# Macaron block: routed expert layer, attention, routed expert layer

A Trainium2 kernel in raw Bass, and a series of changes to it. Each change is traced through the code, then its result is given.

The kernel runs two layers of routed experts with an attention layer between them, over four sequences, as eight units of one layer and one sequence each. Every engine walks the same Python range of ticks, and tables such as `begin`, `pick`, `att`, `route0` and `route1` decide the tick on which each step enters its engine's queue. Semaphores order work across engines; a tick fixes only the order within one queue. Routing, counting and attention share the PSUM bank `ps_a` in turns found from the sorted list `turns`, while expert tiles rotate through three `up_ps` and `h_s` slots and two `down_ps` banks. Rows reach the experts by indirect scatter into `x_rows` and transposing loads, and return by stores to `y_rows` and indirect gathers.

## The inputs

The reference program's inputs, by name, type and shape:

~~~text
L0_attn_x: float32 [4, 512, 128]
L0_attn_Wqkv: float32 [128, 384]
L0_attn_bqkv: float32 [384]
L0_attn_Wout: float32 [128, 128]
L0_attn_bout: float32 [128]
L0_ffn_W_router: float32 [128, 8]
L0_ffn_b_router: float32 [8]
L0_ffn_W1: float32 [8, 128, 512]
L0_ffn_b1: float32 [8, 512]
L0_ffn_W2: float32 [8, 512, 128]
L0_ffn_b2: float32 [8, 128]
~~~

## The kernel

This version passes the check below. Parts that the changes do not touch are left out, as marked.

~~~python
from contextlib import ExitStack
import concourse.bass as bass
from concourse import mybir
P = 128
F32 = mybir.dt.float32
F16 = mybir.dt.float16
I32 = mybir.dt.int32
ALU = mybir.AluOpType
ACT = mybir.ActivationFunctionType
AX_X = mybir.AxisListType.X
EPS = 1e-5
W1_SCALE = 16.0
W2_SCALE = 64.0
HALVED = 0.5 / (W1_SCALE * W2_SCALE)
FAR = -3.0e38
UNITS = [(layer, (b,)) for layer in range(2) for b in range(4)]
def macaron(nc, x, w_qkv, b_qkv, w_out, b_out, w_router, b_router, w1, b1, w2, b2, out):
    BATCH, SEQ, D = x.shape
    E, _, FF = w1.shape
    CH = FF // P
    TB = SEQ // P
    NT = BATCH * TB
    LAYERS = 2
    GROUP = TB * D
    AHEAD = 2
    HALF = E // 2
    assert D == P
    U = len(UNITS)
    more = [(2 * SEQ * len(bs) - E) // P for _, bs in UNITS]
    tiles = [E + m for m in more]
    first = [sum(tiles[:u]) for u in range(U + 1)]
    MAXM = max(more)
    MAXT = max(tiles)
    KMAX = max(len(bs) for _, bs in UNITS) * TB
    unit_of = {(l, b): u for u, (l, bs) in enumerate(UNITS) for b in bs}
    units_in = [sum(l == k for l, _ in UNITS) for k in range(LAYERS)]
    ROUTE_CLOSE = dict(stats=0, var=1, root=2, scale=3, norm=4, hi=6, turn=6, xT=7, lo=7, logits=8, copy=9)
    ROUTE_WIDE = dict(stats=0, var=1, root=1, scale=3, norm=3, hi=5, turn=7, xT=8, lo=7, logits=13, copy=15)
    PICK_CLOSE = dict(one=0, two=1, mask=2, count=3, place=4, slots=5, names=6, scatter=6)
    PICK_WIDE = dict(one=0, two=2, mask=4, count=7, place=9, slots=11, names=12, scatter=12)
    ATT = dict(first=0, second=2, stats=4, var=5, root=5, scale=7, norm=7, bias=9, turn=11, xT=12, kv=14, v=15, query=16,
               kxv=17, q=17, qq=18, kk=18, rk=20, inverse=22, sums=24, rq=26, weight=28, project=30, out=33)
    CLOSE = 2
    ROUTE_LEN, PICK_LEN, ATT_LEN = 16, 12, 36
    route0 = {0: 0, 1: 16, 2: 30, 3: 49}
    pick = {0: 10, 1: 26, 2: 46, 3: 65}
    fold_at = {(0, 0): 9, (0, 1): 9, (0, 2): 14, (0, 3): 14, (1, 0): 15, (1, 1): 15, (1, 2): 16, (1, 3): 23}
    up_hi_at = {(0, 0): 11, (0, 1): 12, (0, 2): 13, (0, 3): 14, (1, 0): 15, (1, 1): 16, (1, 2): 17, (1, 3): 24}
    down_hi_at = {(0, 0): 16, (0, 1): 17, (0, 2): 18, (0, 3): 19, (1, 0): 22, (1, 1): 23, (1, 2): 24, (1, 3): 25}
    up_lo_at = {(0, 0): 17, (0, 1): 17, (0, 2): 18, (0, 3): 18, (1, 0): 21, (1, 1): 21, (1, 2): 22, (1, 3): 24}
    down_lo_at = {(0, 0): 19, (0, 1): 19, (0, 2): 20, (0, 3): 20, (1, 0): 23, (1, 1): 24, (1, 2): 25, (1, 3): 25}
    begin = {0: 30}
    for u in range(1, U):
        begin[u] = begin[u - 1] + 2 * tiles[u - 1]
    GAP = 20
    att = {}
    for u, (l, bs) in enumerate(UNITS):
        for n, b in enumerate(bs):
            if l == 0:
                att[b] = max(begin[u] + 2 * tiles[u] + 4 + GAP + 14 * n, att[b - 1] + 14 if b else 0)
    route1 = {b: att[b] + ATT_LEN for b in range(BATCH)}
    for u in range(units_in[0], U):
        pick[u] = route1[UNITS[u][1][-1]] + ROUTE_LEN
        late = pick[u] + PICK_LEN + 2 - begin[u]
        if late > 0:
            for k in range(u, U):
                begin[k] += late + late % 2
    def close(i, a, b):
        return a if i < CLOSE else b
    turns = sorted([(route0[b] + close(b, ROUTE_CLOSE, ROUTE_WIDE)[k], close(b, ROUTE_CLOSE, ROUTE_WIDE)[e] + route0[b], k, b)
                    for b in range(BATCH) for k, e in (("turn", "xT"), ("logits", "copy"))]
                   + [(route1[b] + ROUTE_WIDE[k], route1[b] + ROUTE_WIDE[e], k, BATCH + b)
                      for b in range(BATCH) for k, e in (("turn", "xT"), ("logits", "copy"))]
                   + [(pick[u] + close(u, PICK_CLOSE, PICK_WIDE)["count"], pick[u] + close(u, PICK_CLOSE, PICK_WIDE)["place"], "count", u)
                      for u in range(U)]
                   + [(att[b] + ATT[k], att[b] + ATT[e], "att_" + k, b) for b in range(BATCH) for k, e in (("turn", "xT"), ("query", "qq"))])
    assert all(p[1] < n[0] or p[2:] == ("turn", n[3]) for p, n in zip(turns, turns[1:])), turns
    in_bank_before = {n[2:]: p[2:] for p, n in zip(turns, turns[1:])}
    spread = max(pick[u] for u in range(U)) + 8
    final = {}
    for u in range(units_in[0], U):
        for n, b in enumerate(UNITS[u][1]):
            final[b] = max(begin[u] + 2 * tiles[u] + 4 + GAP + 8 * n, spread + 2, final[b - 1] + 5 if b else 0)
    share0 = pick[units_in[0] - 1] + PICK_LEN
    share1 = spread
    TICKS = max(final.values()) + 8
    up_at = {begin[u] + 2 * j: (u, j) for u in range(U) for j in range(tiles[u])}
    down_at = {begin[u] + 2 * j + 2 * AHEAD + 1: (u, j) for u in range(U) for j in range(tiles[u])}
    names_at = {begin[us[0]] + 2 * E: us for us in ((0, 1), (2, 3), (4,), (5,), (6,), (7,))}
    def due(n, starts, k):
        return [i for i, t in starts.items() if n - t == k]
    def route_due(n, step, late=0):
        return ([(0, b) for b in range(BATCH) if n == route0[b] + close(b, ROUTE_CLOSE, ROUTE_WIDE)[step] + late]
                + [(1, b) for b in range(BATCH) if n == route1[b] + ROUTE_WIDE[step] + late])
    def pick_due(n, step):
        return [u for u in range(U) if n == pick[u] + close(u, PICK_CLOSE, PICK_WIDE)[step]]
    def att_due(n, step, late=0):
        return due(n, att, ATT[step] + late)
    x_v = x.rearrange("b (p j) d -> b p j d", j=TB)
    out_v = out.rearrange("b (p j) d -> b p j d", j=TB)
    ROOMS = 2
    room_tiles = [max(tiles[u] for u in range(U) if u % ROOMS == r) for r in range(ROOMS)]
    x_rows = [nc.dram_tensor(f"x_rows{r}", (room_tiles[r] * P, 2 * D), F16, kind="Internal").ap() for r in range(ROOMS)]
    y_rows = [nc.dram_tensor(f"y_rows{u}", (tiles[u] * P, D), F32, kind="Internal").ap() for u in range(U)]
    with ExitStack() as ctx:
        def sb(name, shape, dt=F32):
            return ctx.enter_context(nc.sbuf_tensor(name, shape, dt))
        def sem(name):
            return ctx.enter_context(nc.semaphore(name))
        bank = [ctx.enter_context(nc.psum_tensor(f"bank{i}", [P, 512], F32)) for i in range(8)]
# ... lines 111 to 146 left out
        sq = sb("sq", [P, R4])
        root = sb("root", [P, R4])
        rstd = sb("rstd", [P, R4])
        shift = sb("shift", [P, R4])
# ... lines 151 to 176 left out
        wgt = sb("wgt", [P, LAYERS, 2, NT])
        xT = [sb(f"xT{i}", [P, 2, MAXT * P], F16) for i in range(3)]
        h_s = sb("h_s", [P, 3, 2, FF], F16)
        y_sb = [sb(f"y_sb{i}", [P, MAXT, D]) for i in range(2)]
# ... lines 181 to 191 left out
        a_shift = sb("a_shift", [P, NT])
        assert E * FF >= 8 * GROUP and E * CH * D >= 2 * BATCH * GROUP
        w1_room = w1_raw[:, :, :].rearrange("p e f -> p (e f)")
        w2_room = w2_raw[:, :, :, :].rearrange("p e c d -> p (e c d)")
# ... lines 196 to 237 left out
        r_pre = sem("r_pre")
        r_base = sem("r_base")
        r_slot = sem("r_slot")
        r_eid = sem("r_eid")
        r_ex = sem("r_ex")
        s_done = [sem(f"s_done{u}") for u in range(U)]
        CHUNK = 5
        x_ld = [[sem(f"x_ld{i}_{c}") for c in range((MAXT + CHUNK - 1) // CHUNK)] for i in range(3)]
        e_up = sem("e_up")
        e_hi = sem("e_hi")
        e_lo = sem("e_lo")
        e_down = sem("e_down")
        e_y = sem("e_y")
# ... lines 251 to 266 left out
        a_rk = sem("a_rk")
        a_qe = sem("a_qe")
        a_p = sem("a_p")
        a_sum = sem("a_sum")
# ... lines 271 to 276 left out
        def order(l, b):
            return l * BATCH + b
        def cols(l, b):
            return slice(order(l, b) * TB, order(l, b) * TB + TB)
        def span(u):
            bs = UNITS[u][1]
            return slice(bs[0] * TB, (bs[-1] + 1) * TB)
        def chunks(u):
            return [(k, min(k + CHUNK, tiles[u])) for k in range(0, tiles[u], CHUNK)]
        def stores(u):
            return (tiles[u] + 1) // 2
        fold_ps = (up_ps[0], up_ps[1], up_ps[2], down_ps[0], down_ps[1], ps_b, ps_c, ps_b)
        block = ctx.enter_context(nc.Block())
        @block.sync
        def _(sp):
            def row(ap):
                return ap.rearrange("(a n) -> a n", a=1)
            def load_x(b):
                sp.dma_start(res[:, b * TB:(b + 1) * TB, :], x_v[b]).then_inc(x_in[b], 16)
            def load_b1_rows(g):
                es = slice(g * HALF * P, (g + 1) * HALF * P)
                sp.wait_ge(w1_lo, CH * (g + 1))
                sp.wait_ge(b1_lo, 1)
                for h in range(2):
                    for c in range(CH):
                        sp.dma_start(w1_s[h][c][0:1, es], b1_s[h][c:c + 1, es]).then_inc(b1_row[g], 16)
            def load_down(g):
                ks = slice(g * HALF * CH, (g + 1) * HALF * CH)
                sp.dma_start(w2_raw[:, g * HALF:(g + 1) * HALF, :, :].rearrange("p e c d -> p (e c) d"),
                             w2.rearrange("e (c p) d -> p (e c) d", p=P)[:, ks, :]).then_inc(w2_in[g], 16)
            def load_blank(r):
                sp.dma_start(x_rows[r].rearrange("(p j) d -> p j d", p=P),
                             nought[:, :].unsqueeze(1).to_broadcast((P, room_tiles[r], 2 * D))).then_inc(x_blank[r], 16)
# ... lines 310 to 329 left out
            def load_sorted(u):
                sp.wait_ge(s_done[u], 16 * 2 * TB * len(UNITS[u][1]))
                if u >= 3:
                    sp.wait_ge(e_up, first[u - 2])
                for c, (k, m) in enumerate(chunks(u)):
                    sp.dma_start_transpose(xT[u % 3][:, :, k * P:m * P], x_rows[u % ROOMS][k * P:m * P, :]).then_inc(x_ld[u % 3][c], 16)
            def store_rows(u, k, m):
                sp.wait_ge(e_y, first[u] + m)
                sp.dma_start(y_rows[u][k * P:m * P, :].rearrange("(j p) d -> p j d", p=P), y_sb[u % 2][:, k:m, :]).then_inc(y_st[u], 16)
            def store_out(b):
                sp.wait_ge(c_done, order(1, b) + 1)
                sp.dma_start(out_v[b], res[:, b * TB:(b + 1) * TB, :]).then_inc(out_st, 16)
            for n in range(TICKS):
                for u in due(n, begin, -9):
                    load_sorted(u)
                    if u == 0:
# ... lines 346 to 349 left out
                if n in down_at:
                    u, j = down_at[n]
                    if j % 2 or j == tiles[u] - 1:
                        store_rows(u, j - j % 2, j + 1)
                for b in due(n, final, 5):
                    store_out(b)
            sp.wait_ge(out_st, 16 * BATCH)
        @block.gpsimd
        def _(pool):
# ... lines 359 to 395 left out
            def split_biases():
                pool.wait_ge(consts, 22)
                pool.wait_ge(b1_in, 16)
                g.tensor_scalar(b1_raw[:, :], b1_raw[:, :], W1_SCALE, None, ALU.mult).then_inc(b1_hi, 1)
                pool.wait_ge(b1_hi, 1)
                g.tensor_copy(b1_s[0][:, :], b1_raw[:, :]).then_inc(b1_hi, 1)
                pool.wait_ge(b1_hi, 2)
                g.tensor_tensor(b1_s[1][:, :], b1_raw[:, :], b1_s[0][:, :], ALU.subtract).then_inc(b1_lo, 1)
                pool.wait_ge(b2_in, 32)
                pool.wait_ge(b1_lo, 1)
                g.tensor_scalar(b2_raw[0:33, :], b2_raw[0:33, :], 16.0, None, ALU.mult).then_inc(b2_hi, 1)
                pool.wait_ge(b2_hi, 1)
                g.tensor_copy(b2_s[0:33, :], b2_raw[0:33, :]).then_inc(b2_hi, 1)
                pool.wait_ge(b2_hi, 2)
                g.tensor_tensor(b2_s[32:33, :], b2_raw[32:33, :], b2_s[32:33, :], ALU.subtract).then_inc(b2_ok, 1)
                pool.wait_ge(b2_ok, 1)
            def carry_one():
                pool.wait_ge(w1_fold, 2 * CH)
                g.memset(a_xn[:, :, :, 0:1], 1.0).then_inc(a_one, 1)
            def scatter(u):
                l, bs = UNITS[u]
                pool.wait_ge(r_lo, order(l, bs[-1]) + 1)
                pool.wait_ge(r_slot, u + 1)
                if u < ROOMS:
                    pool.wait_ge(x_blank[u], 16)
                else:
                    for c in range(len(chunks(u - ROOMS))):
                        pool.wait_ge(x_ld[(u - ROOMS) % 3][c], 16 * ((u - ROOMS) // 3 + 1))
                for t in range(bs[0] * TB, (bs[-1] + 1) * TB):
                    for c in range(2):
                        g.indirect_dma_start(x_rows[u % ROOMS], bass.IndirectOffsetOnAxis(ap=slot_i[:, l, c, t:t + 1], axis=0),
                                             x_s[:, t, :, :].rearrange("p h d -> p (h d)"), None,
                                             bounds_check=tiles[u] * P - 1, oob_is_err=False).then_inc(s_done[u], 16)
            def gather(u):
                l, bs = UNITS[u]
                pool.wait_ge(y_st[u], 16 * stores(u))
                for b in bs:
                    if l:
                        pool.wait_ge(c_done, order(0, b) + 1)
                    else:
                        pool.wait_ge(w2_lo, 2 * CH)
                    for t in range(TB):
                        for c in range(2):
                            g.indirect_dma_start(back[:, b, c, t, :], None, y_rows[u],
                                                 bass.IndirectOffsetOnAxis(ap=slot_i[:, l, c, b * TB + t:b * TB + t + 1], axis=0)
                                                 ).then_inc(c_got[b], 16)
            split_biases()
            for n in range(TICKS):
                for u in pick_due(n, "scatter"):
                    scatter(u)
                    if u == 1:
                        carry_one()
                for u in range(U):
                    if n == begin[u] + 2 * tiles[u] + 5:
                        gather(u)
        @block.scalar
        def _(act):
            s = nc.scalar
            def load_up(g):
                es = slice(g * HALF, (g + 1) * HALF)
                s.dma_start(w1_raw[:, es, :], w1[es].rearrange("e d f -> d e f")).then_inc(w1_in[g], 16)
            def weight_up_hi(g, c):
                es = slice(g * HALF, (g + 1) * HALF)
                k = g * CH + c
                act.wait_ge(w1_fold, k + 1)
                s.activation(w1_s[0][c][:, :].rearrange("p (e f) -> p e f", e=E)[:, es, :],
                             fold_ps[k][:, :].rearrange("p (e f) -> p e f", e=HALF), ACT.Copy, scale=W1_SCALE).then_inc(w1_hi, 1)
            def weight_down_hi(g, c):
                if c == 0:
                    act.wait_ge(w2_in[g], 16)
                es = slice(g * HALF, (g + 1) * HALF)
                s.activation(w2_s[c][:, :].rearrange("p (e h d) -> p e h d", e=E, h=2)[:, es, 0, :], w2_raw[:, es, c, :],
                             ACT.Copy, scale=W2_SCALE).then_inc(w2_hi, 1)
            def route_root(l, b):
                act.wait_ge(r_var, order(l, b) + 1)
                s.activation(root[:, cols(l, b)], sq[:, cols(l, b)], ACT.Sqrt).then_inc(r_dev, 1)
            def route_norm(l, b, t):
                i = order(l, b)
                if t == 0:
                    act.wait_ge(r_s, i + 1)
                    if i >= 2:
                        act.wait_ge(r_T, i - 1)
                        act.wait_ge(r_lo, i - 1)
                for k in (t, t + 1):
                    r = s.activation(xn[:, i % 2, k, 1:D], res[:, b * TB + k, 1:D], ACT.Identity,
                                     scale=rstd[:, i * TB + k:i * TB + k + 1], bias=shift[:, i * TB + k:i * TB + k + 1])
                if t:
                    r.then_inc(r_xn, 1)
            def route_hi(l, b):
                i = order(l, b)
                act.wait_ge(r_xn, i + 1)
                if i == 0:
                    act.wait_ge(consts, 3)
                if l:
                    act.wait_ge(s_done[unit_of[(0, b)]], 16 * 2 * TB * len(UNITS[unit_of[(0, b)]][1]))
                s.activation(x_s[:, b * TB:(b + 1) * TB, 0, :], xn[:, i % 2, :, :], ACT.Copy).then_inc(r_hi, 1)
            def route_xT(l, b):
                i = order(l, b)
                act.wait_ge(r_T, i + 1)
                if i >= 2:
                    act.wait_ge(r_lg, i - 1)
                s.activation(xnT[:, i % 2, :], ps_a[:, :], ACT.Copy).then_inc(r_xT, 1)
            def shares(l):
                act.wait_ge(r_dlt, sum(units_in[:l + 1]))
                s.activation(ex[:, l, :], dlt[:, l, :], ACT.Exp).then_inc(r_ex, 1)
            def hidden(u, j):
                q = first[u] + j
                act.wait_ge(e_up, q + 1)
                if q >= 3:
                    act.wait_ge(e_down, q - 2)
                s.activation(h_s[:, q % 3, 0, :], up_ps[q % 3][:, :], ACT.Relu).then_inc(e_hi, 1)
            def att_root(b):
                act.wait_ge(a_var, b + 1)
                s.activation(a_root[:, 0, b * TB:(b + 1) * TB], a_sq[:, 0, b * TB:(b + 1) * TB], ACT.Sqrt).then_inc(a_dev, 1)
# ... lines 510 to 522 left out
            def att_xT(b):
                act.wait_ge(a_T, b + 1)
                if b >= 2:
                    act.wait_ge(a_q, b - 1)
                s.activation(a_xT[:, b % 2, :], ps_a[:, :], ACT.Copy).then_inc(a_xTc, 1)
            def att_v(b, h):
                act.wait_ge(a_kvm, 2 * b + h + 1)
                if b >= 2:
                    act.wait_ge(a_kxv, 2 * (b - 2) + h + 1)
                s.activation(v_sb[:, b % 2, 2 * h:2 * h + 2, :],
                             (ps_b, ps_c)[h][:, :].rearrange("p (t n) -> p t n", t=2)[:, :, D:2 * D], ACT.Copy).then_inc(a_v, 1)
            def att_kk(b, h):
                if b >= 2:
                    act.wait_ge(a_kk, 2 * b - 2)
                for t in (2 * h, 2 * h + 1):
                    act.wait_ge(a_kxv, 2 * b + h + 1)
                    r = s.activation(k_sq[:, (b % 2) * TB + t, :], (ps_b, ps_c)[h][:, (t % 2) * 2 * D:(t % 2) * 2 * D + D], ACT.Square,
                                     accum_out=a_sq[:, 1, b * TB + t:b * TB + t + 1])
                r.then_inc(a_kk, 1)
            def att_rk(b):
                act.wait_ge(a_kk, 2 * b + 2)
                s.activation(a_root[:, 1, b * TB:(b + 1) * TB], a_sq[:, 1, b * TB:(b + 1) * TB], ACT.Sqrt).then_inc(a_rk, 1)
            def att_q(b):
                act.wait_ge(a_q, b + 1)
                if b >= 2:
                    act.wait_ge(a_y, b - 1)
                s.activation(q32[:, b % 2, :], ps_a[:, :], ACT.Copy).then_inc(a_qe, 1)
            def att_qq(b):
                s.activation(q_sq[:, b % 2, :], ps_a[:, :], ACT.Square).then_inc(a_qe, 1)
            def att_rq(b):
                act.wait_ge(a_sum, b + 1)
                s.activation(a_root[:, 2, b * TB:(b + 1) * TB], ps_b[:, 0:TB], ACT.Sqrt).then_inc(a_rq, 1)
            load_up(0)
            load_up(1)
            for n in range(TICKS):
                for l, b in route_due(n, "root"):
                    route_root(l, b)
                for h in range(2):
                    for l, b in route_due(n, "norm", h):
                        route_norm(l, b, 2 * h)
                for l, b in route_due(n, "hi"):
                    route_hi(l, b)
                for l, b in route_due(n, "xT"):
                    route_xT(l, b)
                for g, c in due(n, up_hi_at, 0):
                    weight_up_hi(g, c)
                for g, c in due(n, down_hi_at, 0):
                    weight_down_hi(g, c)
                for b in att_due(n, "root"):
                    att_root(b)
                for h in range(2):
                    for b in att_due(n, "norm", h):
                        att_norm(b, 2 * h)
                for b in att_due(n, "xT"):
                    att_xT(b)
                for h in range(2):
                    for b in att_due(n, "v", h):
                        att_v(b, h)
                for b in att_due(n, "q"):
                    att_q(b)
                for b in att_due(n, "qq"):
                    att_qq(b)
                for h in range(2):
                    for b in att_due(n, "kk", h):
                        att_kk(b, h)
                for b in att_due(n, "rk"):
                    att_rk(b)
                for b in att_due(n, "rq"):
                    att_rq(b)
                if n == share0:
                    shares(0)
                if n == share1:
                    shares(1)
# ... lines 596 to 598 left out
        def _(dve):
            v = nc.vector
            count = [0]
            def link(ins):
                count[0] += 1
                ins.then_inc(chain, 1)
                dve.wait_ge(chain, count[0])
            def fold_router():
                dve.wait_ge(wr_in, 32)
                v.tensor_tensor(wr[:, :], wr[:, :], wr_top[:, :], ALU.subtract).then_inc(wr_ok, 1)
            def fold_qkv():
                dve.wait_ge(qkv_in, 32)
                v.tensor_tensor(wqkv[:, :], wqkv[:, :], wqkv_top[:, :], ALU.subtract).then_inc(qkv_less, 1)
            def weight_up_lo(g, c):
                es = slice(g * HALF, (g + 1) * HALF)
                k = g * CH + c
                dve.wait_ge(w1_hi, k + 1)
                hi, lo = (w1_s[h][c][:, :].rearrange("p (e f) -> p e f", e=E)[:, es, :] for h in range(2))
                v.scalar_tensor_tensor(out=lo, in0=fold_ps[k][:, :].rearrange("p (e f) -> p e f", e=HALF), scalar=W1_SCALE, in1=hi,
                                       op0=ALU.mult, op1=ALU.subtract).then_inc(w1_lo, 1)
            def weight_down_lo(g, c):
                es = slice(g * HALF, (g + 1) * HALF)
                dve.wait_ge(w2_hi, g * CH + c + 1)
                hi, lo = (w2_s[c][:, :].rearrange("p (e h d) -> p e h d", e=E, h=2)[:, es, h, :] for h in range(2))
                v.scalar_tensor_tensor(out=lo, in0=w2_raw[:, es, c, :], scalar=W2_SCALE, in1=hi,
                                       op0=ALU.mult, op1=ALU.subtract).then_inc(w2_lo, 1)
            def route_stats(l, b):
                if l == 0:
                    dve.wait_ge(x_in[b], 16)
                i = order(l, b)
                for t in range(TB):
                    r = v.bn_stats(stats[:, i * TB + t, :], res[:, b * TB + t, :])
                link(r)
            def route_var(l, b):
                i = order(l, b)
                for t in range(TB):
                    r = v.bn_aggr(mv[:, i * TB + t, :], stats[:, i * TB + t, :])
                link(r)
                v.tensor_scalar(sq[:, cols(l, b)], mv[:, cols(l, b), 1], EPS, None, ALU.add).then_inc(r_var, 1)
            def route_scale(l, b):
                c = cols(l, b)
                dve.wait_ge(r_dev, order(l, b) + 1)
                link(v.reciprocal(rstd[:, c], root[:, c]))
                v.scalar_tensor_tensor(out=shift[:, c], in0=mv[:, c, 0], scalar=-1.0, in1=rstd[:, c],
                                       op0=ALU.mult, op1=ALU.mult).then_inc(r_s, 1)
            def route_lo(l, b):
                i = order(l, b)
                tt = slice(b * TB, (b + 1) * TB)
                if i == 0:
                    dve.wait_ge(consts, 3)
                dve.wait_ge(r_hi, i + 1)
                v.tensor_tensor(x_s[:, tt, 1, :], xn[:, i % 2, :, :], x_s[:, tt, 0, :], ALU.subtract).then_inc(r_lo, 1)
            def route_logits(l, b):
                dve.wait_ge(r_lg, order(l, b) + 1)
                if l == 0 and b == 0:
                    dve.wait_ge(br_in, 16)
                v.tensor_tensor(lg[:, b * TB:(b + 1) * TB, :], ps_a[:, 0:TB * E].rearrange("p (t e) -> p t e", e=E),
                                b_r[:, :].unsqueeze(1).to_broadcast((P, TB, E)), ALU.add).then_inc(r_lgc, 1)
            def choose(u, c):
                l, bs = UNITS[u]
                tt = span(u)
                N = len(bs) * TB
# ... lines 661 to 671 left out
            def choose_end(u):
                l, bs = UNITS[u]
                tt = span(u)
                if u:
                    dve.wait_ge(r_pre, u)
                v.tensor_tensor(mask16[:, tt, :], oh[:, 0, tt, :], oh[:, 1, tt, :], ALU.add).then_inc(r_mask, 1)
                v.tensor_tensor(dlt[:, l, tt], top[:, 1, tt], top[:, 0, tt], ALU.subtract).then_inc(r_dlt, 1)
            def place(u):
                l, bs = UNITS[u]
                tt = span(u)
                N = len(bs) * TB
# ... lines 683 to 692 left out
                link(v.scalar_tensor_tensor(out=over[:, tt, :], in0=pre[:, 0:N, :], scalar=P - 0.5,
                                            in1=shove[:, :].unsqueeze(1).to_broadcast((P, N, E)), op0=ALU.is_gt, op1=ALU.mult))
                v.tensor_tensor(base[:, tt, :], base[:, tt, :], over[:, tt, :], ALU.add).then_inc(r_base, 1)
            def place_slots(u):
                l, bs = UNITS[u]
                tt = span(u)
                N = len(bs) * TB
                dve.wait_ge(r_base, u + 1)
                link(v.tensor_tensor(t5[:, :, tt, :], oh[:, :, tt, :], base[:, tt, :].unsqueeze(1).to_broadcast((P, 2, N, E)), ALU.mult))
                link(v.tensor_reduce(slot_f[:, :, tt], t5[:, :, tt, :], AX_X, ALU.add))
                v.tensor_copy(slot_i[:, l, :, tt], slot_f[:, :, tt]).then_inc(r_slot, 1)
            def place_experts(u):
                n = more[u]
                link(v.tensor_tensor(t3[0:1, 0:n, :], iota_tile[0:1, 0:n].unsqueeze(2).to_broadcast((1, n, E - 1)),
                                     start_t[0:1, 1:E].unsqueeze(1).to_broadcast((1, n, E - 1)), ALU.is_ge))
                link(v.tensor_reduce(eid_f[0:1, 0:n], t3[0:1, 0:n, :], AX_X, ALU.add))
                v.tensor_scalar(eid[0:1, u, 0:n], eid_f[0:1, 0:n], float(P), None, ALU.mult).then_inc(r_eid, 1)
# ... lines 710 to 716 left out
            def residual(u, j):
                q = first[u] + j
                dve.wait_ge(e_hi, q + 1)
                v.scalar_tensor_tensor(out=h_s[:, q % 3, 1, :], in0=up_ps[q % 3][:, :], scalar=0.0, in1=h_s[:, q % 3, 0, :],
                                       op0=ALU.max, op1=ALU.subtract).then_inc(e_lo, 1)
            def expert_out(u, j):
                q = first[u] + j
                dve.wait_ge(e_down, q + 1)
                if u >= 2:
                    dve.wait_ge(y_st[u - 2], 16 * stores(u - 2))
                v.tensor_reduce(y_sb[u % 2][:, j, :], down_ps[q % 2][:, 0:2 * D].rearrange("p (h d) -> p d h", h=2), AX_X, ALU.add).then_inc(e_y, 1)
# ... lines 728 to 747 left out
            def att_stats(b):
                dve.wait_ge(c_done, b + 1)
                for t in range(TB):
                    r = v.bn_stats(a_stats[:, b * TB + t, :], res[:, b * TB + t, :])
                link(r)
            def att_var(b):
                c = slice(b * TB, (b + 1) * TB)
                for t in range(TB):
                    r = v.bn_aggr(a_mv[:, b * TB + t, :], a_stats[:, b * TB + t, :])
                link(r)
                v.tensor_scalar(a_sq[:, 0, c], a_mv[:, c, 1], EPS, None, ALU.add).then_inc(a_var, 1)
            def att_scale(b):
                c = slice(b * TB, (b + 1) * TB)
                dve.wait_ge(a_dev, b + 1)
                link(v.reciprocal(a_rstd[:, 0, c], a_root[:, 0, c]))
                v.scalar_tensor_tensor(out=a_shift[:, c], in0=a_mv[:, c, 0], scalar=-1.0, in1=a_rstd[:, 0, c],
                                       op0=ALU.mult, op1=ALU.mult).then_inc(a_s, 1)
            def att_bias(b):
                if b == 0:
                    dve.wait_ge(wo_in, 32)
                v.tensor_tensor(res_b[:, b % 2, :, :], res[:, b * TB:(b + 1) * TB, :],
                                b_o[:, :].unsqueeze(1).to_broadcast((P, TB, D)), ALU.add).then_inc(a_rb, 1)
# ... lines 770 to 776 left out
            def att_inverse(b):
                dve.wait_ge(a_rk, b + 1)
                v.reciprocal(a_rstd[:, 1, b * TB:(b + 1) * TB], a_root[:, 1, b * TB:(b + 1) * TB]).then_inc(a_p, 1)
# ... lines 780 to 798 left out
            for n in range(TICKS):
                for l, b in route_due(n, "stats"):
                    route_stats(l, b)
                for l, b in route_due(n, "var"):
                    route_var(l, b)
                    if l == 0 and b == 0:
                        fold_router()
                for l, b in route_due(n, "scale"):
                    route_scale(l, b)
                for l, b in route_due(n, "lo"):
                    route_lo(l, b)
                for l, b in route_due(n, "copy"):
                    route_logits(l, b)
                for u in pick_due(n, "one"):
                    if u == 0:
                        dve.wait_ge(consts, 22)
                    choose(u, 0)
                for u in pick_due(n, "two"):
                    choose(u, 1)
                for u in pick_due(n, "mask"):
                    choose_end(u)
                for u in pick_due(n, "place"):
                    place(u)
                for u in pick_due(n, "slots"):
                    place_slots(u)
                for u in pick_due(n, "names"):
                    place_experts(u)
                if n == share0 + 1:
                    weights(0)
                if n == share1 + 1:
                    weights(1)
                for g, c in due(n, up_lo_at, 0):
                    weight_up_lo(g, c)
                for g, c in due(n, down_lo_at, 0):
                    weight_down_lo(g, c)
                if n == 33:
                    fold_qkv()
                for l, starts in ((0, att), (1, final)):
                    for k in range(2):
                        for b in due(n, starts, k):
                            combine_first(l, b, k)
                        for b in due(n, starts, k + 2):
                            combine_second(l, b, k)
                for b in att_due(n, "stats"):
# ... lines 843 to 864 left out
        def _(pe):
            mm = nc.tensor.matmul
            def bank_is_read(kind, i):
                before, k = in_bank_before[(kind, i)]
                if before == "turn":
                    pe.wait_ge(r_xT, k + 1)
                elif before == "logits":
                    pe.wait_ge(r_lgc, k + 1)
                elif before == "count":
                    pe.wait_ge(r_base, k + 1)
                elif before == "att_turn":
                    pe.wait_ge(a_xTc, k + 1)
                else:
                    pe.wait_ge(a_qe, 2 * k + 2)
            def route_turn(l, b):
                i = order(l, b)
                pe.wait_ge(r_xn, i + 1)
                if i:
                    bank_is_read("turn", i)
                else:
                    pe.wait_ge(consts, 22)
                for t in range(TB):
                    r = nc.tensor.transpose(ps_a[:, t * P:(t + 1) * P], xn[:, i % 2, t, :], ident[:, :])
                r.then_inc(r_T, 1)
            def route_logits(l, b):
                i = order(l, b)
                if i == 0:
                    pe.wait_ge(wr_ok, 1)
                pe.wait_ge(r_xT, i + 1)
                bank_is_read("logits", i)
                for t in range(TB):
                    r = mm(ps_a[:, t * E:(t + 1) * E], xnT[:, i % 2, t * P:(t + 1) * P], wr[:, :], start=True, stop=True)
                r.then_inc(r_lg, 1)
            def count_up(u):
                N = len(UNITS[u][1]) * TB
                pe.wait_ge(r_mask, u + 1)
                bank_is_read("count", u)
                m = mask16[:, span(u), :].rearrange("p t e -> p (t e)")
                o = ps_a[:, 64:64 + (N + 1) * E]
# ... lines 904 to 907 left out
            def fold_up(g, c):
                k = g * CH + c
                if c == 0:
                    pe.wait_ge(w1_in[g], 16)
                if k == 7:
                    pe.wait_ge(w1_lo, 6)
                es = slice(g * HALF, (g + 1) * HALF)
                mm(fold_ps[k][:, :], centre[:, :], w1_raw[:, es, c * P:(c + 1) * P], start=True, stop=True).then_inc(w1_fold, 1)
            def name_experts(us):
                pe.wait_ge(r_eid, us[-1] + 1)
                assert all(more[u] == MAXM for u in us)
                got = nc.values_load_multi_w_load_instructions(
                    eid[0:1, us[0]:us[-1] + 1, :].rearrange("p u m -> p (u m)"), engines=(mybir.EngineType.PE,), min_val=0, max_val=(E - 1) * P,
                    skip_runtime_bounds_check_because="an expert is a count of at most E - 1 starts, and P times that")[1]
                for k, u in enumerate(us):
                    e_of[u] = got[k * MAXM:(k + 1) * MAXM]
            def expert(u, j):
                return j * P if j < E else e_of[u][j - E]
            def product_up(u, j):
                q = first[u] + j
                if u == 0 and j in (0, HALF):
                    pe.wait_ge(b1_row[j // HALF], 16 * 2 * CH)
                for c, (k, m) in enumerate(chunks(u)):
                    if j == k:
                        pe.wait_ge(x_ld[u % 3][c], 16 * (u // 3 + 1))
                e = expert(u, j)
                x_hi, x_lo = xT[u % 3][:, 0, j * P:(j + 1) * P], xT[u % 3][:, 1, j * P:(j + 1) * P]
                for c in range(CH):
                    o = up_ps[q % 3][:, c * P:(c + 1) * P]
                    hi, lo = (w1_s[h][c][:, bass.ds(e, P)] for h in range(2))
                    mm(o, hi, x_hi, start=True, stop=False)
                    mm(o, hi, x_lo, start=False, stop=False)
                    r = mm(o, lo, x_hi, start=False, stop=True)
                r.then_inc(e_up, 1)
            def product_down(u, j):
                q = first[u] + j
                if u == 0 and j in (0, HALF):
                    pe.wait_ge(w2_lo, CH * (1 + j // HALF))
                if q == 0:
                    pe.wait_ge(b2_ok, 1)
                if q < 2:
                    pe.wait_ge(w1_lo, 4 + q)
                    pe.wait_ge(e_lo, q + 1)
                else:
                    pe.wait_ge(e_y, q - 1)
                e = expert(u, j)
                o = down_ps[q % 2]
                for c in range(CH):
                    w = w2_s[c][:, bass.ds(2 * e, 2 * D)]
                    mm(o[:, 0:2 * D], h_s[:, q % 3, 0, c * P:(c + 1) * P], w, start=(c == 0), stop=False, skip_group_check=True)
                    mm(o[:, 0:D], h_s[:, q % 3, 1, c * P:(c + 1) * P], w2_s[c][:, bass.ds(2 * e, D)], start=False, stop=False,
                       skip_group_check=True)
                mm(o[:, 0:D], pick2[:, :], b2_s[:, bass.ds(e, D)], start=False, stop=True, skip_group_check=True).then_inc(e_down, 1)
            def att_turn(b):
                pe.wait_ge(a_n, b + 1)
                bank_is_read("att_turn", b)
                for t in range(TB):
                    r = nc.tensor.transpose(ps_a[:, t * P:(t + 1) * P], a_xn[:, b % 2, t, :], ident[:, :])
                r.then_inc(a_T, 1)
            def att_kv(b, h):
                if h == 0:
                    pe.wait_ge(a_xTc, b + 1)
                    if b:
                        pe.wait_ge(a_res, b)
                    else:
                        pe.wait_ge(bq_in, 16)
                for t in (2 * h, 2 * h + 1):
                    r = mm((ps_b, ps_c)[h][:, (t % 2) * 2 * D:(t % 2 + 1) * 2 * D], a_xT[:, b % 2, t * P:(t + 1) * P], wqkv[:, D:3 * D],
                           start=True, stop=True)
                r.then_inc(a_kvm, 1)
            def att_query(b):
                bank_is_read("att_query", b)
                mm(ps_a[:, :], wqkv[:, 0:D], a_xT[:, b % 2, :], start=True, stop=True).then_inc(a_q, 1)
            def att_sums(b):
                pe.wait_ge(a_kk, 2 * b + 2)
                pe.wait_ge(a_qe, 2 * b + 2)
                for t in range(TB):
                    mm(ps_b[:, t:t + 1], q_sq[:, b % 2, t * P:(t + 1) * P], ones[:, :], start=True, stop=True)
                pe.wait_ge(a_p, b + 1)
                for t in range(TB):
                    r = mm(ps_b[:, 64:65], kxv[:, b % 2, t, :], a_rstd[:, 1, b * TB + t:b * TB + t + 1], start=(t == 0), stop=(t == TB - 1))
                r.then_inc(a_sum, 1)
            def att_project(b):
                pe.wait_ge(a_w, b + 1)
                for t in range(TB):
                    r = mm(ps_c[:, t * D:(t + 1) * D], q32[:, b % 2, t * P:(t + 1) * P], wout_b[:, b % 2, :], start=True, stop=True)
                r.then_inc(a_y, 1)
            e_of = {}
            for n in range(TICKS):
                for l, b in route_due(n, "turn"):
                    route_turn(l, b)
                for l, b in route_due(n, "logits"):
                    route_logits(l, b)
                for u in pick_due(n, "count"):
                    count_up(u)
                for g, c in due(n, fold_at, 0):
                    fold_up(g, c)
                for b in att_due(n, "turn"):
                    att_turn(b)
                for h in range(2):
                    for b in att_due(n, "kv", h):
                        att_kv(b, h)
                for b in att_due(n, "query"):
                    att_query(b)
                for b in att_due(n, "sums"):
                    att_sums(b)
# ... lines 1014 to 1021 left out
_INS = ['L0_attn_x', 'L0_attn_Wqkv', 'L0_attn_bqkv', 'L0_attn_Wout', 'L0_attn_bout', 'L0_ffn_W_router',
        'L0_ffn_b_router', 'L0_ffn_W1', 'L0_ffn_b1', 'L0_ffn_W2', 'L0_ffn_b2']
def kernel(**inputs):
# ... lines 1025 to 1030 left out
    for name in _INS:
        a = _np.ascontiguousarray(inputs[name])
        arrays[f"in_{name}"] = a
        args.append(nc.dram_tensor(f"in_{name}", a.shape, _mybir.dt.from_np(a.dtype), kind="ExternalInput").ap())
    args.append(nc.dram_tensor("out_0", inputs['L0_attn_x'].shape, _mybir.dt.float32, kind="ExternalOutput").ap())
# ... lines 1036 to 1039 left out
~~~

## The check

Each version is built for the chip and then run in the instruction-level simulator with its race detector on. The run must end, and the outputs must be finite and agree with the reference within bounds. A version can fail by a data race (a PSUM bank conflict among them), a semaphore race, a deadlock, NaN or inf, wrong values, a read of memory that it has not written, or a refusal by the build. The simulator fills memory that was never written with NaN and refuses most reads of bytes that still belong to an earlier tile.

## Change 1, to the kernel above

~~~diff
--- before.py
+++ after.py
@@ -960,7 +960,9 @@
                 mm(o[:, 0:D], pick2[:, :], b2_s[:, bass.ds(e, D)], start=False, stop=True, skip_group_check=True).then_inc(e_down, 1)
             def att_turn(b):
                 pe.wait_ge(a_n, b + 1)
-                bank_is_read("att_turn", b)
+                if b:
+                    pe.wait_ge(a_qe, 2 * b)
+                pe.wait_ge(r_base, sum(pick[u] + 4 < att[b] + 10 for u in range(U)))
                 for t in range(TB):
                     r = nc.tensor.transpose(ps_a[:, t * P:(t + 1) * P], a_xn[:, b % 2, t, :], ident[:, :])
                 r.then_inc(a_T, 1)
@@ -976,7 +978,6 @@
                            start=True, stop=True)
                 r.then_inc(a_kvm, 1)
             def att_query(b):
-                bank_is_read("att_query", b)
                 mm(ps_a[:, :], wqkv[:, 0:D], a_xT[:, b % 2, :], start=True, stop=True).then_inc(a_q, 1)
             def att_sums(b):
                 pe.wait_ge(a_kk, 2 * b + 2)
~~~

The change replaces bank_is_read in att_turn with waits on `a_qe` and a computed count of `r_base`, and removes the call from att_query. Two things are to be checked: whether the waits in att_turn cover every earlier reader of `ps_a` without needing a later count_up, and whether att_query overwrites `ps_a` only after its last reader, att_xT or another, has finished.

`att` is 84, 114, 144, 174 and `pick` begins 10, 26, 46, 65, 136, 166, so att_turn waits for `r_base` at 4, 4, 5 and 6. For b = 1 the previous user of `ps_a` is att_query(0), whose readers att_q and att_qq raise `a_qe` to 2. For b = 0, 2 and 3 it is count_up of units 3, 4 and 5; place raises the matching `r_base` on ticks 74, 145 and 175, ahead of turns on 95, 155 and 185. No later count_up is needed.

att_query(1) stands on tick 130. On tick 127 route_turn(1, 0) fills `ps_a`, and its reader is route_xT(1, 0), on the scalar queue at tick 128, which raises `r_xT` to 5. Before att_query(1), att_kv waits for `a_xTc` at 2, raised by att_xT(1) on tick 126, ahead of route_xT in that queue. Its `a_res` wait counts the sequence before.

No PE wait between ticks 127 and 130 counts `r_xT`. The matmul can write the bank while route_xT reads it, which the Trainium skill's PSUM page calls a bank collision.

Verdict: it fails with a data race.

Result: the version failed with a data race.

~~~text
PsumBankConflict: PSUM bank conflict (core 0): PE WRITE(bank5) and the earlier Activation READ(bank5) both use PSUM bank 5, partitions 0-31, and nothing orders them: the earlier instruction is Activation instruction #125 and engine PE is only synchronized with Activation instructions through #123. Two engines may not access one 2048-byte PSUM bank within the same 32-partition quadrant at the same time, reads included and whether or not their bytes overlap (here partitions 0-127 on Activation and 0-127 on PE): the bank is one single-ported RAM per partition and the hardware does not arbitrate. On trn2 the NEFF runs to completion and NRT reports TRAINIUM_NC_ERROR_TYPE_PSUM_COLLISION (NRT_EXEC_COMPLETED_WITH_ERR, code 1004), a colliding read can return corrupted data and a colliding Activation or DVE write is mostly dropped; measured for every pairing of a PE write, an Activation read or write and a DVE read or write in one block, clean across quadrants and across banks. Order the two with a semaphore wait, or put them on different banks. (neuron-cc's scheduler fences such pairs, in a pass concourse does not run; Tile serializes the accesses to each PSUM bank.)
[cut]
~~~

## Change 2, to the kernel above

~~~diff
--- before.py
+++ after.py
@@ -441,7 +441,7 @@
                                                  ).then_inc(c_got[b], 16)
             split_biases()
             for n in range(TICKS):
-                for u in pick_due(n, "scatter"):
+                for u in due(n, pick, PICK_LEN):
                     scatter(u)
                     if u == 1:
                         carry_one()
@@ -555,15 +555,17 @@
             load_up(0)
             load_up(1)
             for n in range(TICKS):
-                for l, b in route_due(n, "root"):
-                    route_root(l, b)
-                for h in range(2):
-                    for l, b in route_due(n, "norm", h):
-                        route_norm(l, b, 2 * h)
-                for l, b in route_due(n, "hi"):
-                    route_hi(l, b)
-                for l, b in route_due(n, "xT"):
-                    route_xT(l, b)
+                for l, starts in ((0, route0), (1, route1)):
+                    for b in due(n, starts, 2):
+                        route_root(l, b)
+                    for b in due(n, starts, 4):
+                        route_norm(l, b, 0)
+                    for b in due(n, starts, 5):
+                        route_norm(l, b, 2)
+                    for b in due(n, starts, 6):
+                        route_hi(l, b)
+                    for b in due(n, starts, 7):
+                        route_xT(l, b)
                 for g, c in due(n, up_hi_at, 0):
                     weight_up_hi(g, c)
                 for g, c in due(n, down_hi_at, 0):
~~~

The change issues every scatter at `pick` plus PICK_LEN and puts the scalar engine's routing steps at fixed offsets 2, 4, 5, 6 and 7 for every sequence. Two things are to be checked: whether the scalar queue's new order around route_xT forms no circular wait with route_turn and bank_is_read, and whether scatter and carry_one at their ticks still precede everything that waits on `s_done` and `a_one`.

Only sequences that used ROUTE_WIDE move: root 1 to 2, norm 3 to 4, hi 5 to 6, xT 8 to 7. The vector steps stay at var 1, scale 3 and lo 7, so each of `r_var`, `r_dev`, `r_s` and `r_hi` is raised on an earlier tick than its wait. route_xT shares tick 7 with route_turn, whose bank_is_read needs `r_base` 2 and 3 for i = 2 and 3, from ticks 30 and 55 against turns on 37 and 56. For i = 4, 5 and 6 it needs `a_xTc` 2, 3 and 4, from att_xT on ticks 126, 156 and 186; route_xT follows on 127, 157 and 187. For i = 7, `r_base` 7 comes from tick 205 against 217. No circle forms.

The gpsimd loop holds only scatter, carry_one and gather. Units 0 and 1 move from ticks 16 and 32 to 22 and 38; the next entries are scatter(2) on 58 and gather(0) on 65. The queue's order and waits are therefore unchanged, so load_sorted(0), now one tick ahead on 21, still gets its `s_done`, and carry_one still follows scatter(1), ahead of attention's first step on tick 84.

Verdict: it passes the check.

Result: the version passed the check.

## Change 3, to the kernel above

This one passes the check and is taken as given; later changes start from it.

~~~diff
--- before.py
+++ after.py
@@ -42,6 +42,7 @@
                kxv=17, q=17, qq=18, kk=18, rk=20, inverse=22, sums=24, rq=26, weight=28, project=30, out=33)
     CLOSE = 2
     ROUTE_LEN, PICK_LEN, ATT_LEN = 16, 12, 36
+    ARRIVE = 18
     route0 = {0: 0, 1: 16, 2: 30, 3: 49}
     pick = {0: 10, 1: 26, 2: 46, 3: 65}
     fold_at = {(0, 0): 9, (0, 1): 9, (0, 2): 14, (0, 3): 14, (1, 0): 15, (1, 1): 15, (1, 2): 16, (1, 3): 23}
@@ -950,6 +951,8 @@
                     pe.wait_ge(e_lo, q + 1)
                 else:
                     pe.wait_ge(e_y, q - 1)
+                    if u and j < AHEAD and begin[u] > begin[u - 1] + 2 * tiles[u - 1]:
+                        pe.wait_ge(e_lo, q + 1)
                 e = expert(u, j)
                 o = down_ps[q % 2]
                 for c in range(CH):
~~~

## Change 4, on top of change 3

~~~diff
--- before.py
+++ after.py
@@ -62,7 +62,7 @@
     route1 = {b: att[b] + ATT_LEN for b in range(BATCH)}
     for u in range(units_in[0], U):
         pick[u] = route1[UNITS[u][1][-1]] + ROUTE_LEN
-        late = pick[u] + PICK_LEN + 2 - begin[u]
+        late = pick[u] + PICK_LEN + ARRIVE - begin[u]
         if late > 0:
             for k in range(u, U):
                 begin[k] += late + late % 2
~~~

The change uses ARRIVE, 18, in place of 2 in `late`, which sets how far `begin` of each second-layer unit lies behind its `pick`. Two things are to be checked: whether the guarded `e_lo` wait in product_down covers every tile whose `e_y` wait does not imply residual's write of `h_s`, and whether the queues at the resulting ticks form no circular wait around load_sorted and gather.

With 15 tiles per unit and `pick[4]` at 136, `late` is 136 + 12 + 18 - 150 = 16, and `begin` for units 4 to 7 becomes 166, 196, 226 and 256. For units 5 to 7 `late` is then 0, so the only gap lies before unit 4, where 166 exceeds 120 + 30. The guard acts there for q = 60 and 61, whose `e_y` counts 59 and 60 come from ticks 151 and 153, before residual. product_down also waits for `e_lo` at 61 and 62, raised by residual on ticks 166 and 168. From q = 62 on, expert_out of q - 2 (tick 171) follows residual of q (tick 170) in what the Trainium skill's PSUM page calls a strict FIFO. The same waits order product_up of q = 63 after the reads of `up_ps[0]`.

load_sorted(4) to (7) stand on ticks 157, 187, 217 and 247; the scatters they await stand on 148, 178, 208 and 238. gather(3), tick 155, needs the eighth store, tick 153, and gather(4), tick 201, the one on 199. Every producer has the earlier tick, so no circle closes.

Verdict: it passes the check.

Result: the version passed the check.
